# A change to a kernel

A Trainium2 kernel in raw Bass. Each change is traced through the code before it is run; then its result is given, and at the end why.

## The inputs

From the reference program:

~~~python
kernel_name = 'mk_gnn_resnorm_d2_gnn_r32_619fd0'
~~~

The reference program's inputs, by name, type and shape:

~~~text
x: float32 [3125, 128]
src: int32 [100000]
dst: int32 [100000]
edge_weight: float32 [100000]
L0_gnn_Wm: float32 [257, 128]
L0_gnn_bm: float32 [128]
L0_gnn_W1: float32 [256, 128]
L0_gnn_b1: float32 [128]
L0_gnn_W2: float32 [128, 128]
L0_gnn_b2: float32 [128]
L1_gnn_W1l: float32 [256, 128]
L1_gnn_b1l: float32 [256]
L1_gnn_W1r: float32 [256, 128]
L1_gnn_W2l: float32 [128, 256]
L1_gnn_b2l: float32 [128]
L1_gnn_W2r: float32 [128, 256]
~~~

## The kernel

This version passes the check below. Parts that the changes do not touch are left out, as marked.

~~~python
import concourse.bass as bass
from concourse import mybir
from contextlib import ExitStack
P = 128
N = 3125
F = 128
HID2 = 256
E = 100000
NT = -(-N // P)
LASTN = N - (NT - 1) * P
SB = 256
NS = -(-E // SB)
LASTE = E - (NS - 1) * SB
NG = -(-NS // 2)
BB = -(-NS // P)
BLAST = NS - (BB - 1) * P
EW = 2 * NG * SB
# ... lines 18 to 35 left out
STARTS = "a superbatch's first destination node, which is below N"
def size(t):
    return LASTN if t == NT - 1 else P
def last_group(t):
    return min(NG - 1, 8 * t + 9)
def turn(t):
    return NG + 5 if t == NT - 1 else last_group(t)
def plan():
# ... lines 44 to 53 left out
    for j in range(5):
        made.append((NG - 3 + j, j, 20, LATE, j == 0))
    return made
PIECES = plan()
DRAIN = ((NG + 4, 5, 0, 8), (NG + 7, 5, 8, 16), (NG + 9, 5, 16, LATE), (NG + 11, 6, 0, LATE))
# ... lines 59 to 62 left out
def gnn_kernel(nc, x, src, dst, w, Wm, bm, W1, b1, W2, b2, W1lT, b1l, W1rT, W2lT, b2l, W2rT, out):
# ... lines 64 to 79 left out
    with ctx:
# ... lines 81 to 107 left out
        ident = sb("ident", [P, P])
        ones_b = sb("ones_b", [P, P], bf16)
        one_r = sb("one_r", [1, P])
        eps = sb("eps", [P, 1])
        scale_c = sb("scale_c", [P, NT])
        large = sb("large", [P, 1], i32)
        cols = sb("cols", [P, 5])
        b2_r = sb("b2_r", [1, F])
        ww9 = sb("ww9", [P, F], bf16)
        w1a, w1b, wc, w2 = (sb(n, [P, F]) for n in ("w1a", "w1b", "wc", "w2"))
        w1r = sb("w1r", [P, HID2])
# ... lines 119 to 122 left out
        bm_c, b1_c, c0_c, b1l_c = cols[:, 0:1], cols[:, 1:2], cols[:, 2:3], cols[:, 3:5]
# ... lines 124 to 136 left out
        (aggT, xr, xTt, hasB, tmp, hT, pt, zr, scB, edge,
         src_n, lo_n, key_n, key3_n, key2_n, gring, hot_l, hot_d, hot_x, S, St, mask, sel, i_key, i_hi, i_rel, quad) = carve(
            area,
            (f32, AW), (f32, F), (f32, P), (f32, P), (f32, P), (f32, P), (bf16, 3, F), (f32, 2, P), (f32, P), (bf16, WR, 512),
            (i32, 2, NS), (f32, 2, NS), (f32, 2, NS), (bf16, 2, 2 * NG), (bf16, NS + 1),
# ... lines 142 to 154 left out
        def x_rows(t):
            return xr_last if t == NT - 1 else xr
        hT_last = gparts[:, NT - 2, :].bitcast(f32)[:, 0:F]
        def hid(t):
            return hT_last if t == NT - 1 else hT
# ... lines 160 to 167 left out
        bank = [ctx.enter_context(nc.psum_tensor(f"bank{i}", [P, 512], f32)) for i in range(8)]
        T_BANK, S_BANK, L_BANK, A_BANK, M0, M1 = bank[0:2], bank[2], bank[3], bank[4:6], bank[6], bank[7]
# ... lines 170 to 188 left out
        l_xr, xr_sb, deg_ps, scale_sb, scale_st = (
            sem(n) for n in ("l_xr", "xr_sb", "deg_ps", "scale_sb", "scale_st"))
        v_ps, hid_sb, o_ps, y_sb, var_sb, sd_sb = (sem(n) for n in ("v_ps", "hid_sb", "o_ps", "y_sb", "var_sb", "sd_sb"))
        x1_sb, x1_T, x1T_sb, zr_ps, zr_sb, parts_sb = (
            sem(n) for n in ("x1_sb", "x1_T", "x1T_sb", "zr_ps", "zr_sb", "parts_sb"))
        x1_st, zr_st = sem("x1_st"), sem("zr_st")
# ... lines 195 to 217 left out
            return 1 + q * DVE_RUN + NT * sum(DVE_TILE[:q]) + (DVE_COUNT if q else 0)
        def by_shape(eng, usual, general):
            eng.wait_ge(large_ready, 1)
            is_large = eng.value_load(large[0:1, 0:1], min_val=0, max_val=P)
            with eng.If(is_large):
                general()
            with eng.Else():
                usual()
        def tiled(table, t, m):
            return table[t * P:(t + m) * P, :].rearrange("(t p) f -> p t f", p=P)
        def slots(k, off):
# ... lines 229 to 235 stand in the diff
        def pieces(k, off=0):
            return [(c, *p) for c, p in enumerate(PIECES) if p[0] + off == k]
        def width(j):
            return min(512, N - 512 * j)
        @block.sync
        def _(sp):
            for i in range(3):
                sp.dma_start(xin[:, 8 * i:8 * i + 8, :], tiled(x, 8 * i, 8)).then_inc(l_x[i], 16)
            sp.dma_start(xin[0:LASTN, NT - 1, :], x[(NT - 1) * P:N, :]).then_inc(l_x[3], 16)
            sp.dma_start(ws[:, :], Wm[F:2 * F, :]).then_inc(l_ws, 16)
            sp.dma_start(ww_row[0:1, :], Wm[2 * F:2 * F + 1, :]).then_inc(l_ww, 16)
            for tile, table in ((wd[:, :], Wm[0:F, :]), (w1a[:, :], W1[0:F, :]), (w1b[:, :], W1[F:2 * F, :]), (w2[:, :], W2),
                                (w1r[:, :], W1rT), (bm_c, bm.rearrange("(p o) -> p o", o=1)),
                                (b1_c, b1.rearrange("(p o) -> p o", o=1)), (b1l_c[:, 0:1], b1l[0:P].rearrange("(p o) -> p o", o=1)),
                                (b1l_c[:, 1:2], b1l[P:HID2].rearrange("(p o) -> p o", o=1)),
                                (b2_r[:, :], b2.rearrange("(o f) -> o f", o=1))):
# ... lines 252 to 291 left out
            def usual():
# ... lines 293 to 300 left out
                def load_quad(c, h0, h1, stored):
                    sp.wait_ge(piece_ps, c)
                    sp.wait_ge(x1_st, 32 * stored)
                    sp.dma_start(quad[:, 0:h1 - h0, :], tiled(parts_d, h0, h1 - h0)).then_inc(l_quad, 16)
                def load_tile(t):
                    if 0 < t < NT - 1:
                        sp.wait_ge(y_sb, t)
                    sp.dma_start(x_rows(t)[0:size(t), :], x[t * P:t * P + size(t), :]).then_inc(l_xr, 16)
                def store_scale(t):
                    k = size(t)
                    sp.wait_ge(scale_sb, t + 1)
                    sp.dma_start(scale_d[0:1, t * P:t * P + k], scB[0:1, 0:k]).then_inc(scale_st, 16)
                def store_x1(t):
                    k = size(t)
                    sp.wait_ge(x1_sb, t + 1)
                    sp.dma_start(x1_d[t * P:t * P + k, :], hid(t)[0:k, :]).then_inc(x1_st, 16)
                    if t < NT - 2:
                        sp.wait_ge(parts_sb, t + 1)
                        sp.dma_start(parts_d[t * P:t * P + k, :], pt[0:k, :, :].rearrange("p a f -> p (a f)")).then_inc(x1_st, 16)
                def store_zr(t):
                    k = size(t)
                    sp.wait_ge(zr_sb, t + 1)
                    sp.dma_start(zr_d.rearrange("(a p) n -> p a n", p=P)[:, :, t * P:t * P + k], zr[:, :, 0:k]).then_inc(zr_st, 16)
# ... lines 324 to 340 stand in the diff
                sp.wait_ge(ae_ps, NS)
                sp.wait_ge(ae_sb, NS)
                sp.wait_ge(x1_st, 32 * (NT - 2))
                for i, (a, b) in enumerate(((0, 8), (8, 16), (16, 20))):
                    sp.dma_start(gparts[:, a:b, :], tiled(parts_d, a, b - a)).then_inc(l_parts[i], 16)
                sp.dma_start(late[:, 0:NT - 22, :], tiled(parts_d, 20, NT - 22)).then_inc(l_parts[2], 16)
                load_tile(NT - 1)
                store_scale(NT - 2)
                store_x1(NT - 2)
                store_zr(NT - 2)
                store_scale(NT - 1)
                for tile, table in ((w1l[:, :], W1lT), (w2lr[:, :, 0:F], W2lT.rearrange("(a p) f -> p a f", p=P)),
                                    (w2lr[:, :, F:2 * F], W2rT.rearrange("(a p) f -> p a f", p=P)),
                                    (b2b[:, :], b2l.rearrange("(o f) -> o f", o=1).broadcast_to([P, F]))):
                    sp.dma_start(tile, table).then_inc(l_tail, 16)
                sp.wait_ge(scale_st, 16 * NT)
                sp.wait_ge(zr_st, 16 * (NT - 1))
                def load_scale(i):
                    j = ORDER[i]
                    if i:
# ... lines 361 to 383 left out
                store_zr(NT - 1)
                sp.wait_ge(x1_st, 32 * (NT - 2) + 32)
                sp.wait_ge(parts_sb, NT)
                sp.wait_ge(zr_st, 16 * NT)
# ... lines 388 to 472 left out
        def _(act):
# ... lines 474 to 490 left out
            nc.scalar.copy(src_f[:, :, :], src_i[:, :, :]).then_inc(src_f_ready, 1)
            act.wait_ge(l_dst, 48)
            nc.scalar.copy(dst_f[:, :, :], dst_i[:, :, :]).then_inc(dst_f_ready, 1)
            def copy_xT(j):
                a, b = 512 * j, min(512 * j + 512, N)
                act.wait_ge(x_T, j + 1)
                nc.scalar.copy(xT[:, a:b], bank[2 + j % 2][:, 0:b - a]).then_inc(x_sb, 1)
# ... lines 498 to 500 left out
            nc.scalar.copy(wp_s[:, 0, :, :], w_s[:, :, :]).then_inc(w_high, 1)
# ... lines 502 to 504 left out
            nc.scalar.copy(wp_s[:, 1, :, :], res[:, :, :]).then_inc(w_mid, 1)
            for j in range(4, NX):
                copy_xT(j)
            for n, (u, tile) in enumerate(((0, lo_n), (1, lo_n), (0, key_n), (1, key_n), (0, key3_n), (1, key3_n))):
                act.wait_ge(nat_T, n + 1)
                nc.scalar.copy(tile[:, u, 0:NS], bank[(6, 7, 0, 1)[n % 4]][:, 0:NS]).then_inc(nat_sb, 1)
            act.wait_ge(nat_T, 7)
            nc.scalar.copy(key2_n[:, 0:NS], bank[0][:, 0:NS]).then_inc(nat_sb, 1)
            act.wait_ge(wd_T, 1)
            nc.scalar.copy(wdT[:, :], bank[5][:, 0:P]).then_inc(wd_sb, 1)
# ... lines 515 to 520 left out
            def usual():
                starts = []
                def adjacent(g):
                    for s in supers(g):
                        if s % RC == 0:
                            starts[:] = nc.values_load_multi_w_load_instructions(
                                d0_r[:, s:min(s + RC, NS)], engines=[mybir.EngineType.Activation], min_val=0, max_val=N - 1,
                                skip_runtime_bounds_check_because=STARTS)[1]
                        at = starts[s % RC]
                        act.wait_ge(ae_ps, s + 1)
                        if s:
                            act.wait_ge(ae_sb, s)
                        nc.scalar.copy(adj[:, :, bass.ds(at, W)], A_BANK[s % 2][:, 0:COLS].rearrange("p (h w) -> p h w", w=W))
                        nc.scalar.copy(aggT[:, bass.ds(at, W)], A_BANK[s % 2][:, 384:384 + W]).then_inc(ae_sb, 1)
                def messages(g):
                    n = edges(g)
                    act.wait_ge(sT_ps, g + 1)
                    if g:
                        act.wait_ge(ae_ps, 2 * g)
# ... lines 540 to 570 stand in the diff
                    act.wait_ge(h1_pre, i + 1)
                    nc.scalar.activation(hB[:, :, 0:width(j)], hB[:, :, 0:width(j)], ACT.Relu).then_inc(h1_sb, 1)
                def of_pair(n, i):
                    t, m = PAIRS[n]
                    return gparts[0:size(t), t:t + m, i * F:(i + 1) * F]
                def split(n):
                    t, m = PAIRS[n]
                    k = size(t)
                    act.wait_ge(gr_ps, n + 1)
                    nc.scalar.copy(of_pair(n, 0), bank[5 + n % 3][0:k, 0:m * HID2].rearrange("p (t f) -> p t f", f=HID2)[:, :, 0:F]).then_inc(g_high, 1)
                    act.wait_ge(g_rest, n + 1)
                    nc.scalar.copy(of_pair(n, 1), gres[0:k, 0:m, :]).then_inc(g_mid, 1)
# ... lines 583 to 587 left out
                for t in range(NT):
                    act.wait_ge(z_var, t + 1)
                    nc.scalar.activation(sd[0:size(t), t % 2:t % 2 + 1], mv[0:size(t), t % 2, 1:2], ACT.Sqrt,
                                         bias=eps[0:size(t), :]).then_inc(z_sd, 1)
            def general():
                def run(q, i):
                    act.wait_ge(q_pe, i * 2 + (pe_at(q) + 2))
                    nc.scalar.copy(q_out[:, :, :], bank[1][:, 0:SB].rearrange("p (u f) -> p u f", f=F)).then_inc(q_act, 1)
# ... lines 596 to 603 left out
                for t in range(NT):
                    k, at = size(t), pe_at(0) + PE_RUN + 5 * t
                    act.wait_ge(q_pe, at + 1)
                    nc.scalar.copy(q_xT[:, 0:k], bank[0][:, 0:k]).then_inc(q_act, 1)
                    act.wait_ge(q_pe, at + 3)
                    nc.scalar.copy(q_aT[:, 0:k], bank[2][:, 0:k]).then_inc(q_act, 1)
                    act.wait_ge(q_pe, at + 4)
                    nc.scalar.activation(q_h[:, 0, 0:k], bank[3][:, 0:k], ACT.Relu, bias=b1_c).then_inc(q_act, 1)
                    act.wait_ge(q_dve, dve_at(1) - NT * 7 + 7 * t + 5)
                    nc.scalar.activation(sd[0:k, 0:1], mv[0:k, 0, 1:2], ACT.Sqrt, bias=eps[0:k, :]).then_inc(q_act, 1)
                runs(1)
                for t in range(NT):
                    k, at = size(t), pe_at(1) + PE_RUN + 3 * t
                    act.wait_ge(q_pe, at + 1)
                    nc.scalar.copy(q_xT[:, 0:k], bank[0][:, 0:k])
                    nc.scalar.copy(q_aT[:, 0:k], bank[2][:, 0:k]).then_inc(q_act, 1)
                    act.wait_ge(q_pe, at + 2)
                    for a in range(2):
                        last = nc.scalar.activation(q_h[:, a, 0:k], bank[3][:, a * P:a * P + k], ACT.Relu, bias=b1l_c[:, a:a + 1])
                    last.then_inc(q_act, 1)
                runs(2)
                for t in range(NT):
                    k = size(t)
                    act.wait_ge(q_dve, dve_at(2) + DVE_RUN + 5 * t + 3)
                    nc.scalar.activation(sd[0:k, 0:1], mv[0:k, 0, 1:2], ACT.Sqrt, bias=eps[0:k, :]).then_inc(q_act, 1)
            by_shape(act, usual, general)
        @block.gpsimd
        def _(pool):
# ... lines 632 to 634 left out
            nc.gpsimd.affine_select(out=ident[:, :], in_=ident[:, :], compare_op=ALU.not_equal, fill=1.0, base=0,
# ... lines 636 to 647 left out
            def usual():
                for g in range(GR, NG):
# ... lines 650 to 682 left out
        def _(dve):
            linked = [0]
            def link(ins):
                linked[0] += 1
                ins.then_inc(order, 1)
                dve.wait_ge(order, linked[0])
# ... lines 689 to 692 left out
            nc.vector.memset(ident[:, :], 0.0).then_inc(clean, 1)
            nc.vector.memset(ones_b[:, :], 1.0)
            nc.vector.memset(one_r[:, :], 1.0)
# ... lines 696 to 699 left out
            link(nc.vector.memset(key3_n[:, :, NS:NS + 1], 0.0))
# ... lines 701 to 704 left out
            link(nc.vector.tensor_copy(num_f[:, :], num_i[:, :]))
            link(nc.vector.tensor_scalar(num_f[:, :], num_f[:, :], 8.0, -float(SLACK), ALU.mult, ALU.add))
            dve.wait_ge(l_ww, 16)
            link(nc.vector.tensor_copy(ww_p[0:1, 0, :], ww_row[0:1, :]))
            link(nc.vector.tensor_tensor(ww_res[0:1, :], ww_row[0:1, :], ww_p[0:1, 0, :], ALU.subtract))
            link(nc.vector.tensor_copy(ww_p[0:1, 1, :], ww_res[0:1, :]))
            nc.vector.tensor_tensor(ww_p[0:1, 2, :], ww_res[0:1, :], ww_p[0:1, 1, :], ALU.subtract).then_inc(ww_ready, 1)
            dve.wait_ge(l_src, 48)
            link(nc.vector.tensor_scalar(hi_i[:, :, :], src_i[:, :, :], 7, None, ALU.logical_shift_right))
            link(nc.vector.tensor_copy(hi_f[:, :, :], hi_i[:, :, :]))
# ... lines 715 to 719 left out
            nc.vector.scalar_tensor_tensor(lo_f[:, :, :], hi_f[:, :, :], -float(P), src_f[:, :, :], ALU.mult, ALU.add).then_inc(rows_ready[0], 1)
# ... lines 721 to 727 left out
            link(nc.vector.tensor_tensor(rel[:, :, :], dst_f[:, :, :], first.broadcast_to([P, BB, SB]), ALU.subtract))
            nc.vector.scalar_tensor_tensor(key_f[:, :, :], hi_f[:, :, :], float(W), rel[:, :, :], ALU.mult, ALU.add).then_inc(rows_ready[1], 1)
# ... lines 730 to 732 left out
            link(nc.vector.tensor_tensor(ends_f[:, :, 0:SB - 1], dst_f[:, :, 0:SB - 1], dst_f[:, :, 1:SB], ALU.not_equal))
            rows_out(1)
            after = dn_f[:, :].unsqueeze(2)
            link(nc.vector.tensor_tensor(ends_f[:, :, SB - 1:SB], dst_f[:, :, SB - 1:SB], after, ALU.not_equal))
            nc.vector.tensor_scalar(mask_s[:, :, :], ends_f[:, :, :], 0.5, -2 * BIG, ALU.subtract, ALU.mult).then_inc(mask_ready, 1)
# ... lines 738 to 740 left out
            link(nc.vector.tensor_tensor(key2_f[:, :, :], dst_f[:, :, P:SB], after.broadcast_to([P, BB, P]), ALU.is_equal))
            nc.vector.scalar_tensor_tensor(key2_f[:, :, :], hi_f[:, :, P:SB], 1.0, key2_f[:, :, :], ALU.add, ALU.mult).then_inc(rows_ready[3], 1)
            rows_out(3)
            nc.vector.scalar_tensor_tensor(key3_f[:, :, :], rel[:, :, :], 1.0, ends_f[:, :, :], ALU.add, ALU.mult).then_inc(rows_ready[2], 1)
# ... lines 745 to 753 left out
            link(nc.vector.tensor_scalar(over[0:1, 2:3], dst_f[0:1, 0, 0:1], 0.0, None, ALU.is_gt))
            link(nc.vector.tensor_scalar(bad[:, 0, :], bad[:, 0, :], float(W - 1), None, ALU.is_gt))
            nc.vector.tensor_reduce(over[:, 0:1], bad[:, :, 0:BB - 1], mybir.AxisListType.XY, ALU.add)
            link(nc.vector.tensor_reduce(over[0:BLAST, 1:2], bad[0:BLAST, :, BB - 1:BB], mybir.AxisListType.XY, ALU.add))
            link(nc.vector.tensor_reduce(over[:, 3:4], over[:, 0:3], mybir.AxisListType.X, ALU.add))
# ... lines 759 to 762 left out
            nc.vector.tensor_copy(c0_c, bank[5][:, 256:257])
            nc.vector.tensor_copy(wc[:, :], bank[5][:, P:2 * P]).then_inc(wc_sb, 1)
            dve.wait_ge(nat_sb, 7)
            def usual():
                def one_hots(g):
                    for s in supers(g):
                        if s >= HR:
                            dve.wait_ge(ae_ps, s - HR + 2)
                        r = s % HR
                        for u in range(2):
                            nc.vector.tensor_scalar(hot_l[:, r, u, :], i_key[:, 0:P], lo_n[:, u, s:s + 1], None, ALU.is_equal)
                            nc.vector.tensor_scalar(hot_d[:, r, u, :], i_key[:, 0:COLS], key_n[:, u, s:s + 1], None, ALU.is_equal)
                        nc.vector.tensor_tensor(hot_x[:, r, 0:NT], i_hi[:, 0:NT], key2_n[:, s:s + 1].broadcast_to([P, NT]),
                                                ALU.is_equal).then_inc(made, 1)
                def pick(g):
                    if g >= 2:
                        dve.wait_ge(ae_ps, 2 * (g - 1))
                    lasts = key3_n[:, :, 2 * g:2 * g + 2].unsqueeze(3).broadcast_to([P, 2, 2, W])
                    near = i_rel[:, 0:W].unsqueeze(1).unsqueeze(1).broadcast_to([P, 2, 2, W])
                    nc.vector.tensor_tensor(sel[:, g % 2, :, :, :], near, lasts, ALU.is_equal).then_inc(picked, 1)
# ... lines 783 to 792 left out
                def add_piece(c, j, first):
                    n = width(j)
                    acc, made_by = aggT[:, 512 * j:512 * j + n], (L_BANK if c < len(PIECES) else bank[j - 5])
                    dve.wait_ge(piece_ps, c + 1)
                    if c:
                        dve.wait_ge(acc_sb, c)
                    if first:
                        nc.vector.tensor_copy(acc, made_by[:, 0:n]).then_inc(acc_sb, 1)
                    else:
                        nc.vector.tensor_tensor(acc, made_by[:, 0:n], acc, ALU.add).then_inc(acc_sb, 1)
                def degrees(t):
                    k = size(t)
# ... lines 805 to 810 stand in the diff
                def hidden(t):
                    k = size(t)
                    dve.wait_ge(v_ps, t + 1)
                    if 0 < t < NT - 1:
                        dve.wait_ge(x1_st, 32 * t)
# ... lines 816 to 830 stand in the diff
                def normed(t):
                    k = size(t)
                    dve.wait_ge(sd_sb, t + 1)
                    link(nc.vector.reciprocal(rs[0:k, 0:1], sd[0:k, 0:1]))
                    nc.vector.tensor_scalar(hid(t)[0:k, :], tmp[0:k, :], mv[0:k, 0, 0:1], rs[0:k, 0:1], ALU.subtract, ALU.mult).then_inc(x1_sb, 1)
                def three_parts(t):
                    k = size(t)
                    p, rest = (pt[0:k] if t < NT - 2 else part(t)[0:k, :].rearrange("p (a f) -> p a f", f=F)), tmp[0:k, :]
                    if t >= NT - 2:
                        dve.wait_ge(ae_ps, NS)
                    dve.wait_ge(x1_sb, t + 1)
                    link(nc.vector.tensor_copy(p[:, 0, :], hid(t)[0:k, :]))
                    link(nc.vector.tensor_tensor(rest, hid(t)[0:k, :], p[:, 0, :], ALU.subtract))
                    link(nc.vector.tensor_copy(p[:, 1, :], rest))
                    nc.vector.tensor_tensor(p[:, 2, :], rest, p[:, 1, :], ALU.subtract).then_inc(parts_sb, 1)
                for k in range(SLOTS):
                    if k < NG:
                        scan(k)
# ... lines 849 to 866 stand in the diff
                        add_piece(len(PIECES) + 1, 6, True)
                def mean(i):
                    j = ORDER[i]
                    n = width(j)
                    dve.wait_ge(l1_ps, i + 1)
                    dve.wait_ge(l_sc, 16 * (i + 1))
                    if i:
                        dve.wait_ge(h1_ps, i)
                    dve.wait_ge(acc_sb, len(PIECES) + 2)
                    link(nc.vector.tensor_tensor(meanT[:, 0:n], bank[i % 3][:, 0:n], aggT[:, 512 * j:512 * j + n], ALU.add))
                    nc.vector.tensor_tensor(meanT[:, 0:n], meanT[:, 0:n], scT[:, 0:n], ALU.mult).then_inc(mean_sb, 1)
                def joined(i):
# ... lines 879 to 883 left out
                    dve.wait_ge(zr_ps, NT)
                    for a in range(2):
                        last = nc.vector.tensor_tensor(hB[:, a, 0:n], bank[3 + a][:, 0:n], zrT[:, a, 0:n], ALU.add)
                    last.then_inc(h1_pre, 1)
                def split(n):
# ... lines 889 to 894 left out
                    link(nc.vector.tensor_tensor(a, a, b2b[0:k, :].unsqueeze(1).broadcast_to([k, m, F]), ALU.add))
# ... lines 896 to 899 left out
                    nc.vector.tensor_tensor(a, b[:, :, F:2 * F], a, ALU.add).then_inc(r_sb, 1)
# ... lines 901 to 909 left out
                def residual(t):
# ... lines 911 to 913 left out
                    nc.vector.tensor_reduce(yv[0:k, i, :], bank[i][0:k, 0:3 * F].rearrange("p (a f) -> p f a", a=3),
                                            mybir.AxisListType.X, ALU.add).then_inc(l2_free, 1)
                    dve.wait_ge(l2_free, t + 1)
                    link(nc.vector.scalar_tensor_tensor(yv[0:k, i, :], yv[0:k, i, :], scale_c[0:k, t:t + 1], rx[0:k, i, :], ALU.mult, ALU.add))
                    link(nc.vector.bn_stats(st[0:k, t % 2, :], yv[0:k, i, :]))
                    nc.vector.bn_aggr(mv[0:k, t % 2, :], st[0:k, t % 2, :]).then_inc(z_var, 1)
                def result(t):
# ... lines 921 to 925 left out
                    link(nc.vector.reciprocal(r, sd[0:k, t % 2:t % 2 + 1]))
                    nc.vector.tensor_scalar(yo[0:k, i, :], yv[0:k, i, :], mv[0:k, t % 2, 0:1], r,
                                            ALU.subtract, ALU.mult).then_inc(out_sb, 1)
# ... lines 929 to 933 left out
            def general():
# ... lines 935 to 938 left out
                def run(q, i):
# ... lines 940 to 944 left out
                    m, op0, op1 = (q_mask, ALU.min, ALU.max) if q == 0 else (q_on, ALU.mult, ALU.add)
# ... lines 946 to 957 left out
                def count(i, n):
# ... lines 959 to 963 left out
                    for a, op in enumerate((ALU.is_le, ALU.is_lt)):
                        for t in range(NT):
                            last = nc.vector.tensor_scalar(q_junk[:, a * NT + t, 0:n], q_dst[:, 0:n], node[:, t:t + 1], None, op, ALU.add,
# ... lines 967 to 969 left out
                    nc.vector.tensor_tensor(q_cnt[:, :, :], q_cnt[:, :, :], q_acc[:, :, :], ALU.add).then_inc(q_dve, 1)
                def normal(at, k, sums):
# ... lines 972 to 978 left out
                    nc.vector.tensor_scalar(q_o[0:k, :], q_y[0:k, :], mv[0:k, 0, 0:1], rs[0:k, 0:1], ALU.subtract, ALU.mult).then_inc(q_dve, 1)
# ... lines 980 to 995 left out
                nc.vector.tensor_tensor(q_scl[:, :], q_scl[:, :], q_has[:, :], ALU.mult).then_inc(q_dve, 1)
                for t in range(NT):
# ... lines 998 to 1001 left out
                    nc.vector.tensor_tensor(q_a[0:k, :], bank[1][0:k, 0:F], q_e[0:k, :], ALU.add).then_inc(q_dve, 1)
                    dve.wait_ge(q_dve, at + 1)
                    nc.vector.tensor_scalar(q_a[0:k, :], q_a[0:k, :], q_has[0:k, t:t + 1], None, ALU.mult).then_inc(q_dve, 1)
                    dve.wait_ge(q_pe, pe_now + 5)
                    nc.vector.tensor_tensor(q_y[0:k, :], bank[4][0:k, 0:F], q_x[0:k, :], ALU.add).then_inc(q_dve, 1)
# ... lines 1007 to 1010 left out
                for t in range(NT):
# ... lines 1012 to 1014 left out
                    nc.vector.tensor_scalar(q_a[0:k, :], q_e[0:k, :], q_scl[0:k, t:t + 1], None, ALU.mult).then_inc(q_dve, 1)
                    dve.wait_ge(q_pe, pe_now + 3)
                    nc.vector.tensor_copy(q_o[0:k, :], bank[4][0:k, 0:F])
                    nc.vector.tensor_tensor(q_r[0:k, :], bank[4][0:k, F:2 * F], q_x[0:k, :], ALU.add).then_inc(q_dve, 1)
                runs(2)
                for t in range(NT):
# ... lines 1021 to 1024 left out
                    nc.vector.scalar_tensor_tensor(q_y[0:k, :], q_e[0:k, :], q_scl[0:k, t:t + 1], q_x[0:k, :], ALU.mult, ALU.add).then_inc(q_dve, 1)
# ... lines 1026 to 1028 left out
        def _(pe):
            pe.wait_ge(consts, 2)
            pe.wait_ge(src_f_ready, 1)
            for u in range(2):
                for c in range(BB):
                    last = nc.tensor.transpose(bank[u][:, c * P:(c + 1) * P], src_f[:, c, u * P:(u + 1) * P], ident[:, :])
            last.then_inc(src_T, 1)
            def x_transposed(j):
                if j >= 2:
                    pe.wait_ge(x_sb, j - 1)
                for t in range(XG * j, min(XG * j + XG, NT)):
                    k, o = size(t), t % XG * P
                    pe.wait_ge(l_x[t // 8], 16)
                    last = nc.tensor.transpose(bank[2 + j % 2][:, o:o + k], xin[0:k, t, :], ident[0:k, 0:k])
# ... lines 1043 to 1051 left out
            def natural(n, rows, u):
# ... lines 1053 to 1057 left out
                for c in range(BB):
                    last = nc.tensor.transpose(b[:, c * P:(c + 1) * P], rows[:, c, u * P:(u + 1) * P], ident[:, :])
# ... lines 1060 to 1078 left out
            pe.wait_ge(bad_ready, 1)
            nc.tensor.matmul(bank[4][0:1, 0:1], over[:, 3:4], over[:, 4:5], start=True, stop=True).then_inc(bad_ps, 1)
            pe.wait_ge(l_par, 16 * 10)
            nc.tensor.transpose(bank[5][:, 0:P], wd[:, :], ident[:, :]).then_inc(wd_T, 1)
            pe.wait_ge(wd_sb, 1)
            nc.tensor.matmul(bank[5][:, P:2 * P], wdT[:, :], w1b[:, :], start=True, stop=True)
            nc.tensor.matmul(bank[5][:, 2 * P:2 * P + 1], w1b[:, :], bm_c, start=True, stop=True).then_inc(wc_ps, 1)
            pe.wait_ge(nat_sb, 7)
            pe.wait_ge(wc_sb, 1)
            pe.wait_ge(large_ready, 1)
            pe.wait_ge(l_ww, 64)
            def usual():
# ... lines 1091 to 1099 stand in the diff
                    if g >= 2:
                        pe.wait_ge(scanned, g - 1)
                    for _ in range(spare(g)):
                        nc.tensor.matmul(o[:, 0:COLS], i_key[:, 0:P], i_key[:, 0:COLS], start=True, stop=True)
                    nc.tensor.matmul(o[:, 0:n], ww9[0:9, :], wp9[:, g % WR, 0:n], start=True, stop=False)
                    pe.wait_ge(landed[g % GR], 64 * (g // GR) + 16 * (n // P))
                    for b in range(n // P):
                        last = nc.tensor.matmul(o[:, b * P:(b + 1) * P], gring[:, g % GR * 4 + b, :], ident[:, :],
                                                start=False, stop=b == n // P - 1, is_transpose=True)
                    last.then_inc(t_ps, 1)
                def products(g):
                    n = edges(g)
                    pe.wait_ge(scanned, g + 1)
                    if g:
                        pe.wait_ge(st_sb, g)
                    for b in range(n // P):
                        last = nc.tensor.transpose(S_BANK[:, b * P:(b + 1) * P], S[:, g % 2, b * P:(b + 1) * P], ident[:, :])
                    last.then_inc(sT_ps, 1)
                def adjacent(g):
                    pe.wait_ge(st_sb, g + 1)
                    pe.wait_ge(picked, g + 1)
                    for s in supers(g):
                        o, r, q = A_BANK[s % 2], s % HR, (s - 1) % HR
                        pe.wait_ge(made, s + 1)
                        if s >= 2:
                            pe.wait_ge(ae_sb, s - 1)
                        for u in range(2):
                            b = s % 2 * 2 + u
                            nc.tensor.matmul(o[:, 384:384 + W], St[:, b * P:(b + 1) * P], sel[:, g % 2, u, s % 2, :],
                                             start=u == 0, stop=u == 1)
                        for u in range(2):
                            last = nc.tensor.matmul(o[:, 0:COLS], hot_l[:, r, u, :], hot_d[:, r, u, :], start=u == 0,
                                                    stop=u == 1 and s == 0)
                        if s:
                            last = nc.tensor.matmul(o[:, 0:COLS].rearrange("p (h w) -> p h w", w=W)[:, :, 0], hot_l[:, q, 1, :],
                                                    hot_x[:, q, 0:NT], start=False, stop=True)
                        last.then_inc(ae_ps, 1)
                def degrees(t):
                    k, c = size(t), t * P
                    pe.wait_ge(l_xr, 16 * (t + 1))
                    pe.wait_ge(ae_sb, supers(last_group(t))[-1] + 1)
                    if t:
# ... lines 1142 to 1162 stand in the diff
                    nc.tensor.transpose(M0[:, 384:384 + k], hid(t)[0:k, :], ident[0:k, 0:k]).then_inc(x1_T, 1)
# ... lines 1164 to 1171 stand in the diff
                    for i in range(3):
                        last = nc.tensor.matmul(o[:, 0:n], row[0:k, i * F:(i + 1) * F], adj[0:k, h, 512 * j:512 * j + n],
                                                start=start and i == 0, stop=stop and i == 2)
                    return last
                def half_piece(c, j, h0, h1, at, load):
                    if at == h0:
                        pe.wait_ge(l_quad, 16 * len([p for p in PIECES[:c + 1] if p[4]]))
                        pe.wait_ge(ae_sb, supers(last_group(4 * j + 3))[-1] + 1)
                        if c:
                            pe.wait_ge(acc_sb, c)
                    for h in (at, at + 1):
                        last = products_of(L_BANK, j, h, quad[:, h - h0, :], h == h0, h == h1 - 1)
                    if at + 2 == h1:
                        last.then_inc(piece_ps, 1)
                def drain_piece(j, h0, h1):
                    for h in range(h0, h1):
                        last = products_of(bank[j - 5], j, h, part(h), h == 0, h == LATE - 1)
# ... lines 1189 to 1196 stand in the diff
                    for c, _, j, h0, h1, load in pieces(k):
# ... lines 1198 to 1214 stand in the diff
                            if i == 0:
                                pe.wait_ge(ae_sb, NS)
                            if i < 3:
                                pe.wait_ge(l_parts[i], 32 if i == 2 else 16)
                            drain_piece(j, h0, h1)
                def layer1(i):
                    if i >= 3:
                        pe.wait_ge(mean_sb, i - 2)
                    for h in range(LATE, NT):
                        last = products_of(bank[i % 3], ORDER[i], h, part(h), h == LATE, h == NT - 1)
                    last.then_inc(l1_ps, 1)
# ... lines 1226 to 1229 left out
                def hidden(i):
                    n = width(ORDER[i])
                    pe.wait_ge(l_tail, 64)
                    pe.wait_ge(mean_sb, i + 1)
                    if i:
                        pe.wait_ge(h1_pre, i)
                    for a in range(2):
                        last = nc.tensor.matmul(bank[3 + a][:, 0:n], w1l[:, a * P:(a + 1) * P], meanT[:, 0:n], start=True, stop=True)
                    last.then_inc(h1_ps, 1)
# ... lines 1239 to 1249 left out
                pe.wait_ge(zr_sb, NT)
                for j in range(NBL + 1):
                    if j + 2 < NBL:
                        layer1(j + 2)
                    if j < NBL:
                        hidden(j)
# ... lines 1256 to 1270 left out
            def general():
                def run(q, i):
# ... lines 1273 to 1275 left out
                    for u in range(2):
                        last = nc.tensor.matmul(bank[0][:, u * P:(u + 1) * P], q_rows[:, u, :], ident[:, :], start=q > 0, stop=q > 0 or u == 1)
                    last.then_inc(q_pe, 1)
                    pe.wait_ge(q_dve, i * 3 + (dve_at(q) + 1 + 2))
                    for u in range(2):
                        last = nc.tensor.transpose(bank[1][:, u * P:(u + 1) * P], q_S[:, u * P:(u + 1) * P], ident[:, :])
# ... lines 1282 to 1289 left out
                for t in range(NT):
                    k, at, act_now = size(t), dve_at(1) - NT * 7 + 7 * t, act_at(0) + ACT_RUN + 4 * t
                    pe.wait_ge(q_tile[0], 32 * t + 16)
                    nc.tensor.transpose(bank[0][:, 0:k], q_x[0:k, :], ident[0:k, 0:k]).then_inc(q_pe, 1)
                    pe.wait_ge(q_act, act_now + 1)
                    nc.tensor.matmul(bank[1][0:k, 0:F], q_xT[:, 0:k], q_wd[:, :], start=True, stop=False)
                    nc.tensor.matmul(bank[1][0:k, 0:F], one_r[0:1, 0:k], q_bm[0:1, :], start=False, stop=True).then_inc(q_pe, 1)
                    pe.wait_ge(q_dve, at + 2)
                    nc.tensor.transpose(bank[2][:, 0:k], q_a[0:k, :], ident[0:k, 0:k]).then_inc(q_pe, 1)
                    pe.wait_ge(q_act, act_now + 2)
                    nc.tensor.matmul(bank[3][:, 0:k], w1a[:, :], q_xT[:, 0:k], start=True, stop=False)
                    nc.tensor.matmul(bank[3][:, 0:k], w1b[:, :], q_aT[:, 0:k], start=False, stop=True).then_inc(q_pe, 1)
                    pe.wait_ge(q_act, act_now + 3)
                    nc.tensor.matmul(bank[4][0:k, 0:F], q_h[:, 0, 0:k], w2[:, :], start=True, stop=False)
                    nc.tensor.matmul(bank[4][0:k, 0:F], one_r[0:1, 0:k], b2_r[0:1, :], start=False, stop=True).then_inc(q_pe, 1)
                runs(1)
                for t in range(NT):
                    k, at, act_now = size(t), dve_at(2) - NT * 2 + 2 * t, act_at(1) + ACT_RUN + 2 * t
                    pe.wait_ge(q_dve, at + 1)
                    nc.tensor.transpose(bank[0][:, 0:k], q_x[0:k, :], ident[0:k, 0:k])
                    nc.tensor.transpose(bank[2][:, 0:k], q_a[0:k, :], ident[0:k, 0:k]).then_inc(q_pe, 1)
                    pe.wait_ge(q_act, act_now + 1)
                    for a in range(2):
                        o = bank[3][:, a * P:a * P + k]
                        nc.tensor.matmul(o, q_w1l[:, a * P:(a + 1) * P], q_aT[:, 0:k], start=True, stop=False)
                        last = nc.tensor.matmul(o, w1r[:, a * P:(a + 1) * P], q_xT[:, 0:k], start=False, stop=True)
                    last.then_inc(q_pe, 1)
                    pe.wait_ge(q_act, act_now + 2)
                    for o, wt in ((bank[4][0:k, 0:F], q_w2l), (bank[4][0:k, F:2 * F], q_w2r)):
                        for a in range(2):
                            last = nc.tensor.matmul(o, q_h[:, a, 0:k], wt[:, a, :], start=a == 0, stop=a == 1 and wt is q_w2l)
                    last = nc.tensor.matmul(bank[4][0:k, F:2 * F], one_r[0:1, 0:k], q_b2l[0:1, :], start=False, stop=True)
# ... lines 1322 to 1343 left out
~~~

## The check

Each version is built for the chip and then run in the instruction-level simulator with its race detector on. The run must end, and the outputs must be finite and agree with the reference within bounds. A version can fail by a data race, a semaphore race, a deadlock, NaN or inf, wrong values, a read of memory that it has not written, or a refusal by the build. The simulator fills memory that was never written with NaN and refuses most reads of bytes that still belong to an earlier tile.

## Change 1, to the kernel above

~~~diff
--- before.py
+++ after.py
@@ -229,7 +229,7 @@
             return k - off if 0 <= k - off < NG else None
         def tiles(k, off):
             return [t for t in range(NT) if turn(t) + off == k]
-        SLOTS = NG + 5 + 12
+        SLOTS = NG + 5 + 16
         PAIRS = [(t, min(2, NT - t)) for j in ORDER for t in range(4 * j, min(4 * j + 4, NT), 2)]
         def pairs_of(i):
             return [n for n, (t, m) in enumerate(PAIRS) if i >= 0 and t // 4 == ORDER[i]]
@@ -324,17 +324,17 @@
                 for k in range(NG + 5):
                     if k < NG:
                         load_edges(k)
-                    for t in tiles(k, 1):
+                    for t in tiles(k, 3):
                         load_tile(t)
-                    for t in tiles(k, 8):
+                    for t in tiles(k, 9):
                         store_scale(t)
-                    for t in tiles(k, 13):
+                    for t in tiles(k, 14):
                         store_x1(t)
-                    for t in tiles(k, 15):
+                    for t in tiles(k, 17):
                         store_zr(t)
                     for c, _, _, h0, h1, load in pieces(k):
                         if load:
-                            load_quad(c, h0, h1, len([t for t in range(NT) if turn(t) + 13 <= k]))
+                            load_quad(c, h0, h1, len([t for t in range(NT) if turn(t) + 14 <= k]))
                 sp.wait_ge(made, NS)
                 sp.wait_ge(picked, NG)
                 sp.wait_ge(t_ps, NG)
@@ -540,31 +540,32 @@
                     nc.scalar.copy(St[:, 0:n], S_BANK[:, 0:n]).then_inc(st_sb, 1)
                 def copy_xr(t):
                     act.wait_ge(deg_ps, t + 1)
-                    nc.scalar.copy(xTt[:, 0:size(t)], M1[:, 256:256 + size(t)]).then_inc(xr_sb, 1)
+                    nc.scalar.copy(xTt[:, 0:size(t)], M1[:, P:P + size(t)]).then_inc(xr_sb, 1)
                 def root(t):
                     act.wait_ge(var_sb, t + 1)
                     nc.scalar.activation(sd[0:size(t), 0:1], mv[0:size(t), 0, 1:2], ACT.Sqrt, bias=eps[0:size(t), :]).then_inc(sd_sb, 1)
                 def copy_x1T(t):
                     act.wait_ge(x1_T, t + 1)
-                    nc.scalar.copy(xTt[:, 0:size(t)], M0[:, 384:384 + size(t)]).then_inc(x1T_sb, 1)
+                    nc.scalar.copy(hasB[:, 0:size(t)], M0[:, 384:384 + size(t)]).then_inc(x1T_sb, 1)
                 def copy_zr(t):
                     act.wait_ge(zr_ps, t + 1)
                     if t:
                         act.wait_ge(zr_st, 16 * t)
                     for a in range(2):
-                        last = nc.scalar.activation(zr[:, a, 0:size(t)], M0[:, a * P:a * P + size(t)], ACT.Identity, bias=b1l_c[:, a:a + 1])
+                        last = nc.scalar.activation(zr[:, a, 0:size(t)], M1[:, (2 + a) * P:(2 + a) * P + size(t)], ACT.Identity, bias=b1l_c[:, a:a + 1])
                     last.then_inc(zr_sb, 1)
                 for k in range(SLOTS):
+                    if slots(k, 2) is not None:
+                        adjacent(k - 2)
                     if slots(k, 1) is not None:
                         messages(k - 1)
-                        adjacent(k - 1)
-                    for t in tiles(k, 11):
+                    for t in tiles(k, 14):
                         copy_zr(t)
-                    for t in tiles(k, 10):
+                    for t in tiles(k, 12):
                         copy_x1T(t)
-                    for t in tiles(k, 7):
+                    for t in tiles(k, 9):
                         root(t)
-                    for t in tiles(k, 3):
+                    for t in tiles(k, 4):
                         copy_xr(t)
                 def relu(i):
                     j = ORDER[i]
@@ -805,6 +806,7 @@
                     dve.wait_ge(xr_sb, t + 1)
                     if t:
                         dve.wait_ge(scale_st, 16 * t)
+                        dve.wait_ge(zr_ps, t)
                     nc.vector.tensor_scalar(hasB[:, 0:k], M1[:, 0:k], 1.0, None, ALU.min)
                     link(nc.vector.tensor_scalar(scB[:, 0:k], M1[:, 0:k], 1.0, None, ALU.max))
                     nc.vector.reciprocal(scB[:, 0:k], scB[:, 0:k]).then_inc(scale_sb, 1)
@@ -816,15 +818,15 @@
                     if t:
                         dve.wait_ge(x1_T, t)
                     h = tmp[:, 0:k]
-                    link(nc.vector.scalar_tensor_tensor(h, M0[:, P:P + k], c0_c, hasB[:, 0:k], ALU.add, ALU.mult))
-                    link(nc.vector.tensor_tensor(h, h, M0[:, 2 * P:2 * P + k], ALU.add))
+                    link(nc.vector.scalar_tensor_tensor(h, M0[:, 0:k], c0_c, hasB[:, 0:k], ALU.add, ALU.mult))
+                    link(nc.vector.tensor_tensor(h, h, M0[:, P:P + k], ALU.add))
                     nc.vector.tensor_scalar(hid(t)[:, 0:k], h, b1_c, 0.0, ALU.add, ALU.max).then_inc(hid_sb, 1)
                 def stats(t):
                     k = size(t)
                     y = tmp[0:k, :]
                     dve.wait_ge(o_ps, t + 1)
-                    nc.vector.tensor_copy(scale_c[0:k, t:t + 1], M1[0:k, P:P + 1])
-                    nc.vector.tensor_tensor(y, M0[0:k, 0:F], x_rows(t)[0:k, :], ALU.add).then_inc(y_sb, 1)
+                    nc.vector.tensor_copy(scale_c[0:k, t:t + 1], M0[0:k, 0:1])
+                    nc.vector.tensor_tensor(y, M0[0:k, 2 * P:2 * P + F], x_rows(t)[0:k, :], ALU.add).then_inc(y_sb, 1)
                     dve.wait_ge(y_sb, t + 1)
                     link(nc.vector.bn_stats(st[0:k, 0, :], y))
                     nc.vector.bn_aggr(mv[0:k, 0, :], st[0:k, 0, :]).then_inc(var_sb, 1)
@@ -849,18 +851,19 @@
                     for c, s, j, h0, h1, _ in pieces(k, 1) + pieces(k):
                         if s + (h1 - h0) // 2 - 1 == k:
                             add_piece(c, j, h0 == 0)
-                    if k < NG:
-                        one_hots(k)
-                        pick(k)
-                    for t in tiles(k, 9):
+                    if slots(k, 1) is not None:
+                        one_hots(k - 1)
+                        pick(k - 1)
+                    for t in tiles(k, 11):
                         three_parts(t)
+                    for t in tiles(k, 10):
+                        normed(t)
                     for t in tiles(k, 8):
-                        normed(t)
+                        stats(t)
                     for t in tiles(k, 6):
-                        stats(t)
-                    for t in tiles(k, 4):
+                        hidden(t)
+                    for t in tiles(k, 5):
                         degrees(t)
-                        hidden(t)
                     if k == NG + 10:
                         add_piece(len(PIECES), 5, True)
                     if k == NG + 12:
@@ -1091,9 +1094,9 @@
                 def spare(g):
                     if pieces(g) or any(h1 - h0 == 4 for _, _, _, h0, h1, _ in pieces(g, 1)):
                         return 0
-                    if g == 0 or tiles(g, 3):
-                        return 26 if g == 0 else 14
-                    return 3 if any(tiles(g, off) for off in (4, 6, 10, 11)) else 6
+                    if g == 0:
+                        return 26
+                    return 3 if any(tiles(g, off) for off in (6, 8, 12, 14)) else 6
                 def rows_T(g):
                     n, o = edges(g), T_BANK[g % 2]
                     pe.wait_ge(l_wp[g % WR], 16 * (g // WR + 1))
@@ -1142,21 +1145,19 @@
                         pe.wait_ge(y_sb, t)
                     for h in range(NT):
                         nc.tensor.matmul(M1[:, 0:k], ones_b[:, :], adj[:, h, c:c + k], start=h == 0, stop=h == NT - 1)
-                    nc.tensor.transpose(M1[:, 256:256 + k], x_rows(t)[0:k, :], ident[0:k, 0:k]).then_inc(deg_ps, 1)
+                    nc.tensor.transpose(M1[:, P:P + k], x_rows(t)[0:k, :], ident[0:k, 0:k]).then_inc(deg_ps, 1)
                 def values(t):
                     k = size(t)
                     pe.wait_ge(xr_sb, t + 1)
-                    if t:
-                        pe.wait_ge(zr_sb, t)
-                    nc.tensor.matmul(M0[:, P:P + k], wc[:, :], xTt[:, 0:k], start=True, stop=True)
-                    nc.tensor.matmul(M0[:, 2 * P:2 * P + k], w1a[:, :], xTt[:, 0:k], start=True, stop=False)
-                    nc.tensor.matmul(M0[:, 2 * P:2 * P + k], w1b[:, :], aggT[:, t * P:t * P + k], start=False, stop=True).then_inc(v_ps, 1)
+                    nc.tensor.matmul(M0[:, 0:k], wc[:, :], xTt[:, 0:k], start=True, stop=True)
+                    nc.tensor.matmul(M0[:, P:P + k], w1a[:, :], xTt[:, 0:k], start=True, stop=False)
+                    nc.tensor.matmul(M0[:, P:P + k], w1b[:, :], aggT[:, t * P:t * P + k], start=False, stop=True).then_inc(v_ps, 1)
                 def outputs(t):
                     k = size(t)
                     pe.wait_ge(hid_sb, t + 1)
-                    nc.tensor.matmul(M0[0:k, 0:F], hid(t)[:, 0:k], w2[:, :], start=True, stop=False)
-                    nc.tensor.matmul(M0[0:k, 0:F], one_r[0:1, 0:k], b2_r[0:1, :], start=False, stop=True)
-                    nc.tensor.matmul(M1[0:k, P:P + 1], scB[0:1, 0:k], one_r[0:1, 0:1], start=True, stop=True).then_inc(o_ps, 1)
+                    nc.tensor.matmul(M0[0:k, 2 * P:2 * P + F], hid(t)[:, 0:k], w2[:, :], start=True, stop=False)
+                    nc.tensor.matmul(M0[0:k, 2 * P:2 * P + F], one_r[0:1, 0:k], b2_r[0:1, :], start=False, stop=True)
+                    nc.tensor.matmul(M0[0:k, 0:1], scB[0:1, 0:k], one_r[0:1, 0:1], start=True, stop=True).then_inc(o_ps, 1)
                 def x1_transposed(t):
                     k = size(t)
                     pe.wait_ge(x1_sb, t + 1)
@@ -1164,8 +1165,10 @@
                 def roots(t):
                     k = size(t)
                     pe.wait_ge(x1T_sb, t + 1)
+                    if t:
+                        pe.wait_ge(zr_sb, t)
                     for a in range(2):
-                        last = nc.tensor.matmul(M0[:, a * P:a * P + k], w1r[:, a * P:(a + 1) * P], xTt[:, 0:k], start=True, stop=True)
+                        last = nc.tensor.matmul(M1[:, (2 + a) * P:(2 + a) * P + k], w1r[:, a * P:(a + 1) * P], hasB[:, 0:k], start=True, stop=True)
                     last.then_inc(zr_ps, 1)
                 def products_of(o, j, h, row, start, stop):
                     k, n = size(h), width(j)
@@ -1189,8 +1192,6 @@
                     if h1 == LATE:
                         last.then_inc(piece_ps, 1)
                 for k in range(SLOTS):
-                    if slots(k, 1) is not None:
-                        products(k - 1)
                     for c, _, j, h0, h1, load in pieces(k, 1):
                         if h1 - h0 == 4:
                             half_piece(c, j, h0, h1, h0 + 2, load)
@@ -1198,17 +1199,19 @@
                         half_piece(c, j, h0, h1, h0, load)
                     if k < NG:
                         rows_T(k)
+                    if slots(k, 2) is not None:
+                        adjacent(k - 2)
                     if slots(k, 1) is not None:
-                        adjacent(k - 1)
-                    for t in tiles(k, 10):
+                        products(k - 1)
+                    for t in tiles(k, 13):
                         roots(t)
-                    for t in tiles(k, 9):
+                    for t in tiles(k, 11):
                         x1_transposed(t)
+                    for t in tiles(k, 7):
+                        outputs(t)
                     for t in tiles(k, 5):
-                        outputs(t)
+                        values(t)
                     for t in tiles(k, 3):
-                        values(t)
-                    for t in tiles(k, 2):
                         degrees(t)
                     for i, (at, j, h0, h1) in enumerate(DRAIN):
                         if at == k:
~~~

### Trace

1. The hunks, in the diff's order.
- `SLOTS` goes from NG+17 to NG+21.
- Sync loop: `load_tile` offset 1→3, `store_scale` 8→9, `store_x1` 13→14, `store_zr` 15→17; the `load_quad` count uses 14.
- ACT: `copy_xr` reads M1[128:256]. `copy_x1T` writes `hasB` instead of `xTt`. `copy_zr` reads M1[256:512]. `adjacent` moves to offset 2; the other offsets become 14, 12, 9, 4.
- DVE `degrees`: adds `wait_ge(zr_ps, t)`.
- DVE `hidden`/`stats`: new M0 columns; the scale column is read from M0[0:k,0:1].
- DVE loop: one_hots/pick lag by one; offsets become 11, 10, 8, 6, 5.
- PE `spare`: filler counts.
- PE `degrees`, `values`, `outputs`: new columns in M0 and M1; the `zr_sb` wait leaves `values`.
- PE `roots`: gains the `zr_sb` wait, reads `hasB`, writes M1[256:512].
- PE loop: `adjacent` at offset 2, before `products`; tile offsets 13, 11, 7, 5, 3.

2. Constants. N=3125 gives NT=25 and LASTN=53. E=100000 with SB=256 gives NS=391 and NG=196. `last_group(t)` is min(195, 8t+9), so turn(0)=9, turn(1)=17, turn(21)=177, turn(22)=185, turn(23)=193. turn(24)=NG+5=201. SLOTS is now 217, slots 0 to 216.

3. Do the engine loops reach every tile? The largest compute offset is 14, and turn(24)+14=215, below 217. ACT `copy_zr(24)` is therefore issued. PE `roots(24)` is at 214 and DVE `three_parts(24)` at 212. Group work at offset 2 ends at slot 197. The longer `SLOTS` covers the compute engines.

4. The sync loop has its own bound, the unchanged `for k in range(NG + 5)`, slots 0 to 200. Each offset is run against it.
- `load_tile`: turn(23)+3=196 is inside; tile 24 is loaded by the explicit `load_tile(NT - 1)`.
- `store_scale`: turn(22)+9=194 is inside; turn(23)+9=202 is outside, covered by `store_scale(NT - 2)`, and tile 24 by `store_scale(NT - 1)`.
- `store_x1`: turn(22)+14=199 is inside; 23 is covered by `store_x1(NT - 2)`.
- `store_zr`: turn(21)+17=194 is inside. turn(22)+17=202 is outside. The explicit calls are `store_zr(NT - 2)`, tile 23, and `store_zr(NT - 1)`, tile 24.
Before the change turn(22)+15=200 was the last slot of the loop, so tile 22 was just included. Now no printed line stores tile 22.

5. What follows from the missing store? In the loop `store_zr` runs for t=0..21, 22 transfers, so `zr_st` reaches 352. ACT `copy_zr(22)` waits `zr_st >= 352` and passes, so `zr_sb` reaches 23. ACT `copy_zr(23)`, at slot 207, waits `zr_st >= 16*23 = 368`. On sync, after the loop, `wait_ge(x1_st, 32 * (NT - 2))` needs 736; x1 stores for tiles 0..22 give 23*32=736, so it passes. Then `store_zr(NT - 2)` waits `zr_sb >= 24`, which only `copy_zr(23)` supplies. ACT needs a 23rd store and sync needs the 24th copy: a cycle. Even without it, sync's `wait_ge(zr_st, 16 * (NT - 1))` needs 384 from 23 stores, 368. The lines left out on sync after that point cannot be reached, so they cannot close it.

6. `hasB` as a double-use buffer. Can DVE `degrees(t+1)` overwrite it while `roots(t)` reads it? Its added wait becomes `zr_ps >= t+1`, which `roots(t)` raises on its last matmul. PE matmuls complete in program order, so the read has ended. The other direction: `copy_x1T(t)` waits `x1_T`, which follows `x1_sb(t)`, `sd_sb`, `o_ps`, `hid_sb`; `hidden(t)` has finished with `hasB`.

7. `xTt`: `copy_xr(t+1)` waits `deg_ps >= t+2`; PE issues `values(t)` at turn+5 before `degrees(t+1)` at turn+11, so the earlier reads are over. `scB` is rewritten by DVE `degrees(t+1)` after `scale_st` and after `zr_ps`, hence after `outputs(t)`.

8. M0 without the old `zr_sb` wait in `values`: `values(t+1)` sits at slot turn(t)+13, after `roots(t)` in the same slot, which waits `x1T_sb >= t+1`. ACT's read of M0[384:] is done. M0[0:k,0:1] is rewritten by `outputs` only after `hid_sb`, by which time `hidden` has read it. Ordered.

9. M1 is now shared by degrees, x transpose and zr. `copy_xr(t+1)` is on ACT at slot turn(t)+12, behind `copy_x1T(t)`. `roots(t)` on PE waits `x1T_sb >= t+1` and `zr_sb >= t`. Does anything order that ACT read of M1[128:256] before the PE write to M1[256:512]? At PE slot turn+13 `products(turn+12)` needs `st_sb >= turn+12`, raised by `messages(turn+11)` earlier in ACT slot turn+12; `adjacent(turn+11)` needs `ae_sb` values from that slot's start. Neither covers `copy_xr(t+1)`. The columns are disjoint but the bank is one, and the Trainium skill's PSUM page says collisions go by bank and quadrant. In addition, after `roots(t)`, ACT `copy_zr(t)` and DVE `degrees(t+1)` may both read M1. In time, the ACT copy is next in its queue while PE has a whole group's transposes and matmuls first, so overlap is possible rather than certain.

10. Does `degrees(t+2)` overwrite M1 while `copy_zr(t)` reads? At slot turn+19 `adjacent(turn+17)` waits `st_sb >= turn+18`, set in ACT slot turn+18, after `copy_zr(t)` at turn+14. That closes it in the steady part.

11. Weighing. The unordered bank sharing in M1 is possible, and depends on how closely two short accesses coincide and on whether disjoint columns count. The missing `store_zr(22)` holds on every schedule: ACT stops at `zr_st >= 368` with 352 and sync at `zr_sb >= 24` with 23. The forecast is a deadlock near the end of the usual path, with a bank conflict on M1 the lesser alternative.

Verdict before the run: it deadlocks (chance of passing: 3 in 100).

### Result

The version failed with a data race.

~~~text
PsumBankConflict: PSUM bank conflict (core 0): PE WRITE(bank7) and the earlier Activation READ(bank7) both use PSUM bank 7, partitions 0-31, and nothing orders them: the earlier instruction is Activation instruction #138 and engine PE is only synchronized with Activation instructions through #137.
Prior Instruction I-3074 : ACT TensorCopy wait:S[deg_ps]>=2 out=[dt.float32@area_set+3266:[[14592, 128], [1, 128]]] in=[dt.float32@bank7_set+128:[[512, 128], [1, 128]]]  update:S[xr_sb]++1
Current Instruction I-20195 :  PE Matmult wait:S[x1T_sb]>=1 out=[dt.float32@bank7_set+256:[[512, 128], [1, 128]]] in=[dt.float32@area_set+3394:[[14592, 128], [1, 128]], dt.float32@w1r_set:[[256, 128], [1, 128]]] start_tensor_calc=True stop_tensor_calc=True tile_size=(128, 128) tile_position=(0, 0) 
~~~

## Trying a fix

Step 9 found this: Activation instruction #138 is `copy_xr(1)`, and the PE write is `roots(0)`, synchronized only through #137 (`copy_x1T(0)`). Repair: `roots` waits for `xr_sb`, DVE `degrees` for `zr_sb`. Steps 4 and 5 also need the missing `store_zr(22)`.

~~~diff
--- before.py
+++ after.py
@@ -348,4 +348,5 @@
                 store_scale(NT - 2)
                 store_x1(NT - 2)
+                store_zr(NT - 3)
                 store_zr(NT - 2)
                 store_scale(NT - 1)
@@ -807,5 +808,5 @@
                     if t:
                         dve.wait_ge(scale_st, 16 * t)
-                        dve.wait_ge(zr_ps, t)
+                        dve.wait_ge(zr_sb, t)
                     nc.vector.tensor_scalar(hasB[:, 0:k], M1[:, 0:k], 1.0, None, ALU.min)
                     link(nc.vector.tensor_scalar(scB[:, 0:k], M1[:, 0:k], 1.0, None, ALU.max))
@@ -1166,4 +1167,5 @@
                     k = size(t)
                     pe.wait_ge(x1T_sb, t + 1)
+                    pe.wait_ge(xr_sb, min(t + 2, NT))
                     if t:
                         pe.wait_ge(zr_sb, t)
~~~

M1 now passes in one chain: `degrees` on PE, `copy_xr`, `roots` of the tile before, `copy_zr`, DVE `degrees`, the next PE `degrees`. Both new waits rest on work issued no later than ACT slot turn+14, so they close no printed cycle. The added store brings `zr_st` to 368 for `copy_zr(23)`. The risk lies in left-out lines: the plan of pieces against the later stores, and buffers sharing `hasB`. A pass is likelier than not. Chance of passing: 77 in 100.

The patched version passed the check.

The pass confirms the three edits together; no edit was tested alone, and the patched version was not run on a chip. The patch cures the fault. It puts `roots(t)` behind ACT `copy_xr(t+1)` and DVE `degrees(t+1)` behind ACT `copy_zr(t)`, and keeps the new lags and columns. The `zr_sb` wait in `roots` now repeats an order that DVE `degrees(t)` and the `hid_sb` wait in `outputs(t)` already give. The name given to #137 is likely, not printed.

## Why change 1 failed

The deciding rule is the message's test by bank and partitions, which the Trainium skill's PSUM page shares: disjoint columns of one bank still collide. Before the change `roots` wrote M0, so no root product met the read of x rows in M1, and the `xr_sb` wait in `values` came before the next PE write there.

A chip is exposed too: on overlap that page gives `PSUM_COLLISION` and mostly wrong data for the reader.

The trace in hindsight. Step 9 found the exact pair, and its search of `st_sb` and `ae_sb` was right. Step 11 went wrong by ranking it as depending "on how closely two short accesses coincide and on whether disjoint columns count". The message reports missing order ("nothing orders them"), and the PSUM page says disjoint columns collide. The conflict also arises at tiles 0 and 1, PE slot 22, long before ACT blocks in `copy_zr(23)` at slot 207.

The deadlock of steps 4 and 5 stands on the printed lines, but the failing run reported the bank conflict and not that deadlock. The patched version has `store_zr(NT - 3)`, which supplies the missing store of tile 22.

Step 9's second pair, ACT `copy_zr(t)` against DVE `degrees(t+1)`, is closed by the `zr_sb` wait in DVE `degrees`.

Step 10 covered only the steady part. At the tail no group is left, but PE slot 204 issues `x1_transposed(23)` before `degrees(24)`. Its wait for `x1_sb` 24 follows `normed(23)` and so `root(23)`, which ACT issues at slot 202, behind `copy_zr(22)` at slot 199. In the patched version the order also runs through DVE `degrees(23)`, which waits for `zr_sb` 23, and the `y_sb` wait of PE `degrees(24)`.

To carry over. When a change moves results into a PSUM bank that another engine also reads or writes, look for a wait that orders the two accesses by bank and quadrant, not by column. In a forecast of what the check reports, an unordered pair in the first tiles ranks ahead of a certain deadlock in the last ones.
